# A change to a kernel

A Trainium2 kernel in raw Bass. Each change is traced through the code before it is run; then its result is given, and at the end why.

## The inputs

From the reference program:

~~~python
kernel_name = 'mk_prb_d2_jaxref_r8_e65a12'
~~~

The reference program's inputs, by name, type and shape:

~~~text
L0_attn_hidden_states: float32 [4, 256, 256]
L0_attn_q_a_w: float32 [192, 256]
L0_attn_q_a_ln_w: float32 [192]
L0_attn_q_a_ln_b: float32 [192]
L0_attn_q_b_w: float32 [2048, 192]
L0_attn_q_rope_w: float32 [1024, 192]
L0_attn_kv_a_w: float32 [128, 256]
L0_attn_kv_a_ln_w: float32 [64]
L0_attn_kv_a_ln_b: float32 [64]
L0_attn_kv_b_w: float32 [4096, 64]
L0_attn_o_w: float32 [256, 2048]
L0_ffn_w_norm: float32 [256]
L0_ffn_w_router: float32 [256, 32]
L0_ffn_w_gate: float32 [32, 256, 176]
L0_ffn_w_up: float32 [32, 256, 176]
L0_ffn_w_down: float32 [32, 176, 256]
L0_ffn_sw_gate: float32 [256, 704]
L0_ffn_sw_up: float32 [256, 704]
L0_ffn_sw_down: float32 [704, 256]
L0_ffn_w_shared_gate: float32 [256, 1]
L1_attn_Wq: float32 [256, 256]
L1_attn_Wk: float32 [256, 256]
L1_attn_Wv: float32 [256, 256]
L1_attn_Wo: float32 [256, 256]
L1_attn_o_norm_w: float32 [16]
L1_ffn_Wg: float32 [8, 256]
L1_ffn_W1: float32 [896, 256]
L1_ffn_W2: float32 [256, 896]
L1_ffn_W3: float32 [896, 256]
L1_ffn_A1: float32 [8, 32, 256]
L1_ffn_B1: float32 [8, 896, 32]
L1_ffn_A2: float32 [8, 32, 896]
L1_ffn_B2: float32 [8, 256, 32]
L1_ffn_A3: float32 [8, 32, 256]
L1_ffn_B3: float32 [8, 896, 32]
~~~

## The kernel

This version passes the check below. Parts that the changes do not touch are left out, as marked.

~~~python
from contextlib import ExitStack
import numpy as np
import concourse.bass as bass
from concourse import mybir
F32 = mybir.dt.float32
F32R = mybir.dt.float32r
BF16 = mybir.dt.bfloat16
U32 = mybir.dt.uint32
ALU = mybir.AluOpType
ACT = mybir.ActivationFunctionType
AX = mybir.AxisListType
P = 128
B, S, D = 4, 256, 256
TOK = B * S
NT = TOK // P
QT = S // P
KD = D // P
H0, QL, KVL, DN, DR, DV = 16, 192, 64, 128, 64, 128
PAIRS = H0 // 2
UNITS = 2 * B
LATW = QL + KVL + 2 * DR
E0, TOPK0, F0, FS, CAP = 32, 4, 176, 704, 128
FH = F0 // 2
NF = -(-FS // P)
SETS = 2
EPP = 5
LOOPED = PAIRS - 2
TURNS = {(0, 0): 0, (1, 2): 1, (3, 1): 2, (4, 2): 3, (6, 1): 4}
GATES = {(0, 2): 0, (2, 1): 1, (4, 0): 2, (5, 2): 3, (7, 1): 4}
HIDDEN = {(0, 2): 0, (2, 1): 1, (4, 1): 2, (5, 2): 3, (7, 1): 4}
FIRST_ROWS, FIRST_GATE, FIRST_HIDDEN = (6, 1), (7, 1), (7, 1)
assert EPP * LOOPED == E0 - 2
H1, CHUNK, TOPK1 = 16, 32, 4
D1 = D // H1
NB = S // CHUNK
GROUPS = 8
HG = H1 // 2
F1, E1, R1 = 896, 8, 32
ER = E1 * R1
NF1 = F1 // P
CH = 512
BIG = 1e30
HUGE = 3e38
def columns(spec):
    at, out = 0, {}
    for name, n in spec:
        out[name] = (at, n)
        at += n
    return out, at
CF, CF_N = columns([("ident", P), ("q_even", S), ("q_odd", S), ("q_sin", S), ("k_cos", QT * DR), ("k_sin", QT * DR),
# ... lines 51 to 53 left out
CB, CB_N = columns([("ident", P), ("before", P), ("ones", P), ("causal", P)])
BC, BC_N = columns([("lat_w", QL + KVL), ("lat_b", QL + KVL), ("w_norm", D), ("o_norm", D1)])
SMALL = 2304
REGIONS = (SMALL, 4 * NT * D, 18432, 6672, 6400)
ROUNDED = 3 * 2 * TOK
SB_COLS = CF_N + BC_N + NT * D + sum(REGIONS)
def tables():
    cf = np.zeros((P, CF_N), np.float32)
    cb = np.zeros((P, CB_N), np.float32)
    def put(name, a):
        at, n = CF[name]
        cf[:, at:at + n] = np.asarray(a, np.float32).reshape(P, n)
    def putb(name, a):
        at, n = CB[name]
        cb[:, at:at + n] = a
# ... lines 69 to 82 left out
    put("iota", np.tile(np.arange(E0), (P, 1)))
# ... lines 84 to 87 left out
    put("sin1", np.concatenate([-s1, s1], -1).reshape(QT, P, D1).transpose(1, 0, 2))
    own = np.arange(S)[:, None] // CHUNK
    n = np.arange(NB)[None, :]
    def rows(a):
        return np.repeat(a.reshape(QT, P, 1, NB), H1, 2).transpose(1, 0, 2, 3)
# ... lines 93 to 95 left out
    put("later", np.tile(NB - 1 - np.arange(NB), (P, 1)))
    mine = (i[:, None] // D1 == np.arange(HG)[None, :]).astype(np.float32)
    put("head_mean", mine / CHUNK)
    put("head_scale", -mine * D1 ** -0.5)
    put("eps_norm", np.full((P, 1), 1e-5))
    putb("ident", np.eye(P))
    putb("before", i[:, None] < i[None, :])
    putb("ones", 1.0)
    putb("causal", np.where(i[None, :] > i[:, None], BIG, 0.0))
    return cf, cb.astype(mybir.dt.np(BF16))
def lay_out(a):
    f = {k: np.asarray(v) for k, v in a.items()}
    def tiles(w):
        return w.reshape(-1, P, w.shape[1]).transpose(1, 0, 2)
    def rep(*v):
        return np.tile(np.concatenate(v)[None, :], (P, 1))
    def swap(w):
        return np.concatenate([w[..., DR // 2:, :], w[..., :DR // 2, :]], -2)
# ... lines 114 to 148 left out
    def __init__(self, whole, at, n):
        self.whole, self.at, self.end = whole, at, at + n
    def take(self, *shape):
        n = int(np.prod(shape))
        assert self.at + n <= self.end, "the strip is full"
        ap = self.whole[:, self.at:self.at + n]
        self.at += n
        if len(shape) == 2:
            return ap.rearrange("p (a b) -> p a b", b=shape[1])
        if len(shape) == 3:
            return ap.rearrange("p (a b c) -> p a b c", b=shape[1], c=shape[2])
        return ap
    def take_b(self, *shape):
        n = int(np.prod(shape))
        ap = self.take(n // 2).bitcast(BF16)
        if len(shape) == 2:
            return ap.rearrange("p (a b) -> p a b", b=shape[1])
        if len(shape) == 3:
            return ap.rearrange("p (a b c) -> p a b c", b=shape[1], c=shape[2])
        return ap
def along(ap, *dims):
    for at, n in dims:
        ap = ap.unsqueeze(at)
        shape = list(ap.shape)
        shape[at] = n
        ap = ap.broadcast_to(shape)
    return ap
def at_least(eng, sem, n):
    if not isinstance(n, int) or n > 0:
        eng.wait_ge(sem, n)
def program(nc, t, y):
    ctx = ExitStack()
    with ctx:
        def sem(name):
            return ctx.enter_context(nc.semaphore(name))
        sb = ctx.enter_context(nc.sbuf_tensor("sb", [P, SB_COLS], F32))
        rd = ctx.enter_context(nc.sbuf_tensor("rounded", [P, ROUNDED], F32))
        cb = ctx.enter_context(nc.sbuf_tensor("cb", [P, CB_N], BF16))
        bank = [ctx.enter_context(nc.psum_tensor(f"bank{i}", [P, 512], F32)) for i in range(8)]
# ... lines 188 to 196 left out
        def strip(region):
            return Strip(region, 0, region.shape[1])
        def table(name, *shape):
            at, n = CF[name]
            ap = cf[:, at:at + n]
            if len(shape) == 2:
                return ap.rearrange("p (a b) -> p a b", b=shape[1])
            return ap
        def row(name):
            at, n = BC[name]
            return rows[:, at:at + n]
        def tableb(name):
            at, n = CB[name]
            return cb[:, at:at + n]
# ... lines 211 to 331 left out
        buf = nc.dram_tensor("expert_in", [E0 * CAP, D], F32).ap()
        res = nc.dram_tensor("expert_out", [E0 * CAP, D], F32).ap()
# ... lines 334 to 362 left out
            sem(n) for n in ("at_s", "at_min", "at_exp", "at_inv", "at_norm", "at_t", "at_tout", "at_pv", "at_ctx"))
        op_mm, op_add = sem("op_mm"), sem("op_add")
        l1_sd = sem("l1_sd")
        w3_in, b13_in, w2_in = sem("w3_in"), sem("b13_in"), sem("w2_in")
        qkv_mm, rope_mul, rope_add, v_out, qkT_mm, qkT_out = (
            sem(n) for n in ("qkv_mm", "rope_mul", "rope_add", "v_out", "qkT_mm", "qkT_out"))
        kmean_set, kmean_done, blk_mm, blk_step = (sem(n) for n in ("kmean_set", "kmean_done", "blk_mm", "blk_step"))
        blk_beats, blk_count, rest_beats, rest_count = (
            sem(n) for n in ("blk_beats", "blk_count", "rest_beats", "rest_count"))
        r1_step, r1_sub, r1_exp, r1_own, r1_share = (sem(n) for n in ("r1_step", "r1_sub", "r1_exp", "r1_own", "r1_share"))
        fill_mm, fill_out, step_mask, low_rank = (sem(n) for n in ("fill_mm", "fill_out", "step_mask", "low_rank"))
        bl_q, bl_bias, bl_s, bl_min, bl_exp, bl_inv, bl_t, bl_tout, bl_v, bl_o = (
            sem(n) for n in ("bl_q", "bl_bias", "bl_s", "bl_min", "bl_exp", "bl_inv", "bl_t", "bl_tout", "bl_v", "bl_o"))
        on_sq, on_step, on_sd, on_done = (sem(n) for n in ("on_sq", "on_step", "on_sd", "on_done"))
        f_mm, f_silu, f_h, f_x, f_x2, f_a2, f_am2, f_down = (
            sem(n) for n in ("f_mm", "f_silu", "f_h", "f_x", "f_x2", "f_a2", "f_am2", "f_down"))
        y_done, stored = sem("y_done"), sem("stored")
        def r(ap):
            return ap.bitcast(F32R)
        def merged(w):
            return w.rearrange("p (h c) -> p h c", h=2)[:, :, 0:DR]
        def rope(w):
            return w.rearrange("p (h c) -> p h c", h=2)[:, :, DR:3 * DR]
        def fills():
            out = [("low", j, h, c) for j in range(2) for h in range(2) for c in range(TOK // CH)]
            out += [("mask", k, h, c) for k in range(2) for h in range(2) for c in range(TOK // CH)]
            return out + [("share", k, 0, c) for k in range(2) for c in range(TOK // CH)]
        def turn_bank(g):
            return g % 4 if g < 8 else (2 if g < 12 else 6) + g % 2
        def uses():
            out = [(0, 0)]
            for f in range(1, NF1):
                out += [(f, 0), (f - 1, 1)]
            return out + [(NF1 - 1, 1)]
        first_heads, rest_heads = slice(0, QT * H1), slice(QT * H1, NT * H1)
        def compare(eng, heads, beats, step, d):
            eng.tensor_tensor(beats[d - 1], score_blk[:, heads, 0:NB - d], score_blk[:, heads, d:NB], ALU.is_ge)\
                .then_inc(step, 1)
        def count(eng, heads, beats, compared, step):
            ranks = rank.rearrange("p t (h n) -> p (t h) n", n=NB)[:, heads, :]
            for d in range(1, NB):
                eng.wait_ge(compared, d)
                eng.tensor_tensor(ranks[:, :, d:NB], ranks[:, :, d:NB], beats[d - 1], ALU.add).then_inc(step, 1)
                eng.wait_ge(step, 2 * d - 1)
                eng.tensor_tensor(ranks[:, :, 0:NB - d], ranks[:, :, 0:NB - d], beats[d - 1], ALU.subtract)\
                    .then_inc(step, 1)
                eng.wait_ge(step, 2 * d)
        block = ctx.enter_context(nc.Block())
        @block.sync
        def _(sp):
            x_t = t["x"].rearrange("(t p) d -> p t d", p=P)
            for i in range(4):
                sp.dma_start(acc[:, 2 * i:2 * i + 2, :], x_t[:, 2 * i:2 * i + 2, :]).then_inc(x_in[i], 16)
            sp.dma_start(cf, t["consts"]).then_inc(cf_in, 16)
            sp.dma_start(rows, t["rows"]).then_inc(rows_in, 16)
# ... lines 418 to 422 left out
            def expert_gate_up(e, s):
                sp.dma_start(w_gu[s], t["w_gate_up"][bass.ds(e, 1)].rearrange("o p k n -> p (o k) n"))\
                    .then_inc(ew_in[s], 16)
            def expert_down(e, s):
                sp.dma_start(w_dn[s][0:FH], t["w_down"][bass.ds(e, 1)].rearrange("o p k n -> p (o k) n"))\
                    .then_inc(ed_in[s], 16)
            def expert_rows(e, s):
                sp.dma_start(xe[:, s, :], buf[bass.ds(e * CAP, CAP), :]).then_inc(eb_in[s], 16)
# ... lines 431 to 435 left out
            def pair_weights(p, i):
                rows_r = t["w_rope"][bass.ds(p, 1)].rearrange("o l g c -> l (o g c)")
                sp.dma_start(w_pair[i], t["w_pair"][bass.ds(p, 1)].rearrange("o p n -> p (o n)")).then_inc(pair_in[i], 16)
                sp.dma_start(rope_raw[i][:, 0, :], rows_r[0:P]).then_inc(pair_in[i], 16)
                for a in (0, QL - P):
                    sp.dma_start(rope_raw[i][a:a + QL - P, 1, :], rows_r[P:QL]).then_inc(pair_in[i], 16)
# ... lines 442 to 447 left out
            def next_experts(base, odd):
                for j in range(EPP):
                    e, s = base + j, (odd + j) % SETS
                    sp.wait_ge(ex_g, e + 1)
                    expert_rows(e + SETS, s)
                    expert_gate_up(e + SETS, s)
                    sp.wait_ge(ex_done, e + 1)
                    expert_down(e + SETS, s)
# ... lines 456 to 472 left out
            sp.dma_start(b13, t["b13"]).then_inc(b13_in, 16)
            sp.wait_ge(bl_q, GROUPS * HG)
            sp.wait_ge(bl_s, GROUPS * HG)
            for dst, name in ((w2, "w2"), (a2, "a2"), (b2, "b2")):
                sp.dma_start(dst, t[name]).then_inc(w2_in, 16)
# ... lines 478 to 482 left out
        def _(pool):
# ... lines 484 to 487 left out
            for u in range(2 * NF):
                pool.wait_ge(sh_act, 2 * u + 2)
                pool.tensor_tensor(hT[:, u // 2, (u % 2) * CH:(u % 2 + 1) * CH], sgate[:, u % 2, :], sup[:, u % 2, :],
                                   ALU.mult).then_inc(sh_h, 1)
            def split_rope(i, before):
                pool.wait_ge(pair_in[i], 64 * before + 64)
                nothing = zeros.rearrange("p (g c) -> p g c", g=2)
                for k, hi, lo in ((0, w_hi[i], w_lo[i]), (1, w_rhi[i], w_rlo[i])):
                    raw = rope_raw[i][:, k, :].rearrange("p (g c) -> p g c", g=2)
                    pool.tensor_tensor(r(rope(hi)), raw, nothing, ALU.add).then_inc(rope_split, 1)
                for n, (k, hi, lo) in enumerate(((0, w_hi[i], w_lo[i]), (1, w_rhi[i], w_rlo[i]))):
                    raw = rope_raw[i][:, k, :].rearrange("p (g c) -> p g c", g=2)
                    pool.wait_ge(rope_split, 4 * (2 * before + i) + 1 + n)
                    pool.tensor_tensor(r(rope(lo)), raw, rope(hi), ALU.subtract).then_inc(rope_split, 1)
            for p in range(2):
# ... lines 503 to 509 left out
            pool.sem_inc(ye_free, SETS)
            def store(e, s, before):
                pool.wait_ge(ex_y, e + 1)
                pool.dma_start(res[bass.ds(e * CAP, CAP), :], ye[:, s, :]).then_inc(y_stored[s], 16)
                pool.wait_ge(y_stored[s], 16 * before + 16)
                pool.sem_inc(ye_free, 1)
            with pool.Fori(0, LOOPED // 2) as i:
# ... lines 517 to 546 left out
        def _(act):
# ... lines 548 to 551 left out
            def turned_copy(g, dst):
                act.wait_ge(turned, g + 1)
                act.activation(dst[:, :, (g % 4) * 2 * P:(g % 4 + 1) * 2 * P],
                               bank[turn_bank(g)][:, :].rearrange("p (k n) -> p k n", k=KD), ACT.Copy)\
                    .then_inc(turned_out, 1)
# ... lines 557 to 574 left out
            def expert_tanh(e, s):
                act.wait_ge(ex_g, e + 1)
                act.activation(e_act[0:FH, s], bank[1][0:FH, 0:2 * P].rearrange("p (f n) -> p f n", f=2), ACT.Tanh,
                               scale=0.5).then_inc(ex_act, 1)
            def experts_in(u, base, odd, count=EPP):
                for place in range(3):
                    j = GATES.get((u, place), count)
                    if j < count:
                        expert_tanh(base + j + 1, (odd + j + 1) % 2)
            def unit(p, u):
                g = UNITS * p + u
                copy_probsT(act, g - 3, (u - 3) % 4)
                act.wait_ge(at_min, g + 1)
                at_least(act, at_t, g - 3)
                for q in range(QT):
                    act.activation(probs[:, u % 4, q, :], bank[3 + u % 2][:, q * S:(q + 1) * S], ACT.Exp, scale=-1.0,
                                   bias=row_min[:, u % 4, q:q + 1], accum_out=row_sum[:, u % 4, q:q + 1])\
                        .then_inc(at_exp, 1)
            def copy_probsT(act, g, slot):
                if isinstance(g, int) and g < 0:
                    return
                act.wait_ge(at_t, g + 1)
                at_least(act, at_pv, g - 1)
                act.activation(probsT[:, slot % 2], bank[5 + slot % 2][:, :].rearrange("p (a b) -> p a b", a=QT), ACT.Copy)\
                    .then_inc(at_tout, 1)
# ... lines 600 to 611 left out
                copy_probsT(act, g, g % 4)
            act.wait_ge(cf_in, 16)
            for i in range(NT):
                act.wait_ge(ln_mv, NT + i + 1)
                act.activation(sd[:, i:i + 1], mv[:, i, 1:2], ACT.Sqrt, bias=table("eps_norm")).then_inc(l1_sd, 1)
                if i in (3, 5, 7):
                    turned_copy(8 + (i - 3) // 2, x1T)
            for i in range(NT):
                if i == 4:
                    turned_copy(11, x1T)
                act.wait_ge(qkv_mm, i + 1)
                src = bank[5 + 2 * (i % 2)]
                act.activation(v_tok[:, i, :], src[:, 0:D], ACT.Copy)
                act.activation(logit1[:, i, :], src[:, D:D + E1], ACT.Copy).then_inc(v_out, 1)
            for i in range(NT):
                act.wait_ge(qkT_mm, i + 1)
                act.activation(qkT[:, :, i * P:(i + 1) * P], bank[i % 4][:, :].rearrange("p (a n) -> p a n", a=4), ACT.Copy)\
                    .then_inc(qkT_out, 1)
            act.wait_ge(r1_sub, 1)
            act.activation(expo1, logit1, ACT.Exp).then_inc(r1_exp, 1)
            for n, (what, j, h, c) in enumerate(fills()):
                act.wait_ge(fill_mm, n + 1)
                cols = slice(c * CH, (c + 1) * CH)
                dst = {"low": am_step[j][:, h, cols], "mask": r((first_maskT, second_maskT)[j][:, h, cols]),
                       "share": shareT[:, j, cols]}[what]
                act.activation(dst, bank[4 + n % 4][:, :], ACT.Copy).then_inc(fill_out, 1)
            def unit1(g, u):
                copy_probs1T(g - 2, (u - 2) % HG)
                act.wait_ge(bl_min, 2 * g + 2)
                at_least(act, bl_t, g - 3)
                at_least(act, bl_inv, g - 3)
                for q, (a, b) in enumerate(((0, P), (P, 3 * P))):
                    act.activation(probs1[:, u % 4, a:b], masked[:, u % 4, a:b], ACT.Exp, scale=-1.0,
                                   bias=row_min[:, u % 4, q:q + 1], accum_out=row_sum[:, u % 4, q:q + 1])\
                        .then_inc(bl_exp, 1)
            def copy_probs1T(g, u):
                if isinstance(g, int) and g < 0:
                    return
                act.wait_ge(bl_t, g + 1)
                at_least(act, bl_v, g - 1)
                act.activation(probs1T[:, u % 2, :], bank[5 + u % 2][:, 0:3 * P], ACT.Copy).then_inc(bl_tout, 1)
            for u in range(HG):
                unit1(u, u)
            with act.Fori(0, GROUPS // 2 - 1) as i:
                for k in range(2):
                    for u in range(HG):
                        unit1(HG * (2 * i + 1 + k) + u, u)
            for u in range(HG):
                unit1(HG * (GROUPS - 1) + u, u)
            for g in range(GROUPS * HG - 2, GROUPS * HG):
                copy_probs1T(g, g % HG)
            act.wait_ge(bl_o, GROUPS * HG)
            act.activation(squares, o_tok.rearrange("p t (h d) -> p (t h) d", d=D1), ACT.Square).then_inc(on_sq, 1)
            act.wait_ge(on_step, 2)
            act.activation(o_sd, o_var, ACT.Sqrt).then_inc(on_sd, 1)
            m = 0
            for c in range(TOK // CH):
                for n, (f, k) in enumerate(uses()):
                    act.wait_ge(f_mm, m + 1)
                    at_least(act, f_x, m - 1)
                    act.activation(f_act[:, m % 2, :], bank[2 * (f % 3)][:, :], ACT.Silu).then_inc(f_silu, 1)
                    m += 1
                    if c == 0 and n == 4:
                        for g in range(12, 16):
                            turned_copy(g, oT)
        @block.vector
        def _(dve):
            for i in range(NT):
                dve.wait_ge(x_in[i // 2], 16)
                dve.bn_stats(stats[:, i, :], acc[:, i, :]).then_inc(ln_stats, 1)
            for i in range(NT):
                dve.wait_ge(ln_stats, i + 1)
                dve.bn_aggr(mv[:, i, :], stats[:, i, :]).then_inc(ln_mv, 1)
            dve.wait_ge(ln_mv, NT)
            dve.tensor_scalar(var, mv[:, :, 1], 1e-5, None, ALU.add).then_inc(ln_var, 1)
            dve.wait_ge(ln_sd, 1)
            dve.reciprocal(rstd, sd).then_inc(ln_rstd, 1)
# ... lines 689 to 813 left out
            def rows_out(s):
                dve.tensor_copy(xeT[s], bank[1][:, 0:KD * P].rearrange("p (k n) -> p k n", k=KD)).then_inc(ex_tout, 1)
            def results_out(e, s, rows):
                dve.wait_ge(ex_done, e + 1)
                dve.wait_ge(ye_free, e + 1)
                dve.tensor_copy(ye[:, s, :], bank[1][:, KD * P:KD * P + D]).then_inc(ex_y, 1)
                if rows:
                    rows_out(1 - s)
            def hidden(e, s):
                dve.wait_ge(ex_act, e + 1)
                gate_up = bank[1][0:FH, :].rearrange("p (j f n) -> p j f n", j=2, f=2)
                dve.scalar_tensor_tensor(e_gu[0:FH, s], e_act[0:FH, s], 1.0, gate_up[:, 0], ALU.add, ALU.mult)\
                    .then_inc(ex_gu, 1)
                dve.wait_ge(ex_gu, e + 1)
                dve.scalar_tensor_tensor(e_hid[0:FH, s], e_gu[0:FH, s], 0.5, gate_up[:, 1], ALU.mult, ALU.mult)\
                    .then_inc(ex_h, 1)
            def experts_in(u, place, base, odd, count=EPP):
                j = TURNS.get((u, place), EPP)
                if j <= count and j < EPP:
                    results_out(base + j, (odd + j) % 2, j < count)
                j = HIDDEN.get((u, place), count)
                if j < count:
                    hidden(base + j + 1, (odd + j + 1) % 2)
            def effective_qk(p, i):
                dve.wait_ge(at_m, 2 * p + 1)
                at_least(dve, at_q, 6 * (p - 1))
                m = bank[0][:, :].rearrange("p (h k n) -> p h k n", h=2, k=2)[:, :, :, 0:KVL]
                for k, hi in ((0, w_hi[i]), (1, w_rhi[i])):
                    dve.tensor_copy(r(merged(hi)), m[:, :, k]).then_inc(at_split, 1)
                for k, hi, lo in ((0, w_hi[i], w_lo[i]), (1, w_rhi[i], w_rlo[i])):
                    dve.wait_ge(at_split, 2 * p + 1 + k)
                    ins = dve.tensor_tensor(r(merged(lo)), m[:, :, k], merged(hi), ALU.subtract)
                ins.then_inc(at_eff, 1)
            def effective_vo(p, where):
                dve.wait_ge(at_m, 2 * p + 2)
                for h in range(2):
                    rows_h = slice(h * KVL, (h + 1) * KVL)
                    ins = dve.tensor_copy(w_vo[rows_h, bass.ds(p, 1), :], where[rows_h, h * D:(h + 1) * D].unsqueeze(1))
                ins.then_inc(at_eff, 1)
# ... lines 853 to 868 left out
            def minimum(g, u):
                dve.wait_ge(at_s, g + 1)
                at_least(dve, at_exp, 2 * g - 6)
                dve.tensor_reduce(row_min[:, u % 4, :], bank[3 + u % 2][:, :].rearrange("p (q n) -> p q n", q=QT),
                                  AX.X, ALU.min).then_inc(at_min, 1)
            def normalise(g, u):
                dve.wait_ge(at_exp, 2 * g + 2)
                dve.reciprocal(row_inv[:, u % 4, :], row_sum[:, u % 4, :]).then_inc(at_inv, 1)
                dve.wait_ge(at_inv, g + 1)
                for q in range(QT):
                    ins = dve.tensor_scalar(probs[:, u % 4, q, :], probs[:, u % 4, q, :], row_inv[:, u % 4, q:q + 1], None,
                                            ALU.mult)
                ins.then_inc(at_norm, 1)
            def context(g, p, u):
                dve.wait_ge(at_pv, g + 1)
                b, h = u // 2, u % 2
                dve.tensor_copy(ctxT[h * KVL:(h + 1) * KVL, bass.ds(p, 1), b * S:(b + 1) * S],
                                bank[2 + 5 * h][0:KVL, 0:S].unsqueeze(1)).then_inc(at_ctx, 1)
# ... lines 887 to 904 left out
            def first_expert(u, place):
                if (u, place) == FIRST_ROWS:
                    dve.wait_ge(ex_t, 1)
                    rows_out(0)
                if (u, place) == FIRST_HIDDEN:
                    hidden(0, 0)
# ... lines 911 to 920 left out
            G = PAIRS * UNITS
# ... lines 922 to 925 left out
            def normal1(i):
                dve.wait_ge(l1_sd, i + 1)
                dve.reciprocal(rstd[:, i:i + 1], sd[:, i:i + 1]).then_inc(ln_rstd, 1)
                dve.wait_ge(ln_rstd, i + 2)
                dve.tensor_scalar(xn1[:, i, :], acc[:, i, :], mv[:, i, 0:1], rstd[:, i:i + 1], ALU.subtract, ALU.mult)\
                    .then_inc(xn_done, 1)
# ... lines 932 to 967 left out
            dve.wait_ge(qkT_out, NT)
            dve.tensor_reduce(kblock, qkT[:, 2:4, :].rearrange("p k (n c) -> p k n c", c=CHUNK), AX.X, ALU.add)\
                .then_inc(kmean_done, 1)
            dve.wait_ge(kmean_done, 1)
# ... lines 972 to 1014 left out
                compare(dve, first_heads, beats_first, blk_beats, d)
            count(dve, first_heads, beats_first, blk_beats, blk_count)
            def own_queries(G, b, k, u):
                at_least(dve, bl_s, HG * (G - 1))
                dve.tensor_scalar(q_head[k][:, u, :], qkT[:, k, bass.ds(b * S, S)], table("head_scale")[:, u:u + 1], None,
                                  ALU.mult).then_inc(bl_q, 1)
            def own_bias(G, b, k):
                at_least(dve, bl_min, 2 * HG * (G - 1))
                if not (isinstance(b, int) and b == 0):
                    dve.wait_ge(rest_count, 2 * (NB - 1))
                half = slice(k * HG * NB, (k + 1) * HG * NB)
                dve.tensor_scalar(bias_g[:, k], rank[:, bass.ds(QT * b, QT), half], TOPK1 - 0.5, BIG, ALU.is_gt, ALU.mult)\
                    .then_inc(bl_bias, 1)
                dve.wait_ge(bl_bias, 2 * G + 1)
                by_head = bias_g[:, k].rearrange("p q (u n) -> p q u n", n=NB)
                dve.tensor_tensor(by_head, by_head,
                                  along(table("future", QT, NB), (2, HG)), ALU.max)\
                    .then_inc(bl_bias, 1)
            def masked_minimum(g, G, k, u, meanwhile):
                dve.wait_ge(bl_s, g + 1)
                dve.wait_ge(bl_bias, 2 * G + 2)
                at_least(dve, bl_exp, 2 * g - 6)
                meanwhile()
                for q, (a, b) in enumerate(((0, P), (P, 3 * P))):
                    n = (b - a) // CHUNK
                    dve.tensor_tensor_reduce(
                        masked[:, u % 4, a:b].rearrange("p (n c) -> p n c", c=CHUNK),
                        bank[3 + u % 2][:, a:b].rearrange("p (n c) -> p n c", c=CHUNK),
                        along(bias_g[:, k, q, u * NB:u * NB + n], (2, CHUNK)), 1.0, HUGE, ALU.add, ALU.min,
                        row_min[:, u % 4, q:q + 1]).then_inc(bl_min, 1)
            def inverse(g, u):
                dve.wait_ge(bl_exp, 2 * g + 2)
                at_least(dve, bl_o, g - 3)
                dve.reciprocal(row_inv[:, u % 4, :], row_sum[:, u % 4, :]).then_inc(bl_inv, 1)
            def head_out(g, b, k, u):
                dve.wait_ge(bl_v, g + 1)
                dve.wait_ge(bl_inv, g + 1)
                h = (k * HG + u) * D1
                dve.tensor_tensor(o_tok[:, bass.ds(QT * b, QT), h:h + D1],
                                  bank[2 + 5 * (u % 2)][:, 0:2 * P].rearrange("p (q n) -> p q n", q=QT)[:, :, u * D1:(u + 1) * D1],
                                  along(row_inv[:, u % 4, :], (2, D1)), ALU.mult).then_inc(bl_o, 1)
            def group(G, b, k, before, after):
                if after is not None:
                    own_bias(G + 1, after, 1 - k)
                for u in range(HG):
                    g = HG * G + u
                    masked_minimum(g, G, k, u, lambda: own_queries(G + 1, after, 1 - k, u) if after is not None else None)
                    if u >= 4:
                        head_out(g - 4, b, k, u - 4)
                    elif before is not None:
                        head_out(g - 4, before, 1 - k, u + 4)
                    if u >= 2 or before is not None:
                        inverse(g - 2, (u - 2) % HG)
                    if before is None and u < NB - 1:
                        compare(dve, rest_heads, beats_rest, rest_beats, u + 1)
            own_bias(0, 0, 0)
            for u in range(HG):
                own_queries(0, 0, 0, u)
            group(0, 0, 0, None, 0)
            with dve.Fori(0, GROUPS // 2 - 1) as i:
                group(2 * i + 1, i, 1, i, i + 1)
                group(2 * i + 2, i + 1, 0, i, i + 1)
            group(GROUPS - 1, B - 1, 1, B - 1, None)
            G = GROUPS * HG
            inverse(G - 2, HG - 2)
            inverse(G - 1, HG - 1)
            for g in range(G - 4, G):
                head_out(g, B - 1, 1, g % HG)
            o_heads = o_tok.rearrange("p t (h d) -> p (t h) d", d=D1)
            o_var_f, o_inv_f = o_var.rearrange("p t h -> p (t h)"), o_inv.rearrange("p t h -> p (t h)")
            dve.wait_ge(on_sq, 1)
            dve.tensor_reduce(o_var_f, squares, AX.X, ALU.add).then_inc(on_step, 1)
            dve.wait_ge(on_step, 1)
            dve.tensor_scalar(o_var, o_var, 1.0 / D1, 1e-6, ALU.mult, ALU.add).then_inc(on_step, 1)
            dve.wait_ge(on_sd, 1)
            dve.reciprocal(o_inv, o_sd).then_inc(on_step, 1)
            dve.wait_ge(on_step, 3)
            dve.tensor_tensor(o_heads, o_heads, along(o_inv_f, (2, D1)), ALU.mult).then_inc(on_step, 1)
            dve.wait_ge(on_step, 4)
            dve.tensor_tensor(o_heads, o_heads, along(row("o_norm"), (1, NT * H1)), ALU.mult).then_inc(on_done, 2)
            m = 0
            for c in range(TOK // CH):
                cols = slice(c * CH, (c + 1) * CH)
                for f, k in uses():
                    dve.wait_ge(f_silu, m + 1)
                    dve.tensor_tensor(f_act[:, m % 2, :], f_act[:, m % 2, :], bank[2 * (f % 3) + 1][:, :], ALU.mult)\
                        .then_inc(f_h, 1)
                    dve.wait_ge(f_h, m + 1)
                    if k == 0:
                        at_least(dve, f_a2, c)
                        dve.tensor_tensor(h_first[:, f, :], f_act[:, m % 2, :], shareT[:, 0, cols], ALU.mult)\
                            .then_inc(f_x, 1)
                    else:
                        at_least(dve, f_down, 4 * c)
                        dve.tensor_tensor(h_both[:, f, :], f_act[:, m % 2, :], shareT[:, 1, cols], ALU.mult)\
# ... lines 1110 to 1126 left out
        def _(pe):
            def turn(g, src, ready):
                pe.wait_ge(ready, 2 * (g % 4) + 2)
                at_least(pe, turned_out, g - 3)
                for k in range(KD):
                    for i in range(2):
                        mm = pe.transpose(bank[g % 4][:, (2 * k + i) * P:(2 * k + i + 1) * P],
                                          src[:, 2 * (g % 4) + i, k * P:(k + 1) * P], ident)
                mm.then_inc(turned, 1)
# ... lines 1136 to 1155 left out
            def shared_up(u):
                f, c = u // 2, u % 2
                at_least(pe, sh_act, 2 * u - 2)
                for j in range(2):
                    for k in range(KD):
                        mm = pe.matmul(bank[2 * (u % 2) + j][:, :],
                                       sw_up[:, k, (j * NF + f) * P:(j * NF + f + 1) * P],
                                       x2T[:, k, c * CH:(c + 1) * CH], start=(k == 0), stop=(k == KD - 1))
                mm.then_inc(sh_mm, 1)
            def latents_turn(i):
                at_least(pe, latT_out, 5 * (i - 1))
                dst = bank[4 + i % 2][:, :].rearrange("p (a n) -> p a n", a=4)
                pe.transpose(dst[:, 0, :], lat[:, i, 0:P], ident)
                pe.transpose(dst[:, 1, :], kv_tok[:, i, 0:2 * KVL], ident)
                pe.transpose(dst[:, 2, :], kv_tok[:, i, KVL:3 * KVL], ident)
                pe.transpose(dst[:, 3, :], lat[:, i, P:QL + QL - P], ident).then_inc(latT_mm, 1)
            pe.wait_ge(up_in, 16)
            for u in range(2 * NF):
# ... lines 1174 to 1177 left out
                if u == 7:
                    pe.wait_ge(rt_mask, 1)
                    pe.wait_ge(cb_in, 16)
                    pe.matmul(bank[6][:, 0:NT * E0], tableb("before"), maskb.rearrange("p t e -> p (t e)"),
                              start=True, stop=False, skip_group_check=True)
                    for i in range(NT - 1):
# ... lines 1184 to 1190 left out
            for i in range(NT):
# ... lines 1192 to 1195 left out
                mm.then_inc(sh_down, 1)
            def rows_turn(s, before):
                pe.wait_ge(eb_in[s], 16 * before + 16)
                for k in range(KD):
                    mm = pe.transpose(bank[1][:, k * P:(k + 1) * P], xe[:, s, k * P:(k + 1) * P], ident)
                return mm
            def gate_up(e, s, before):
                pe.wait_ge(ex_tout, e + 1)
                pe.wait_ge(ew_in[s], 16 * before + 16)
                for j in range(4):
                    for k in range(KD):
                        mm = pe.matmul(bank[1][0:FH, j * P:(j + 1) * P], w_gu[s][:, k, j * FH:(j + 1) * FH],
                                       xeT[s][:, k, :], start=(k == 0), stop=(k == KD - 1))
                mm.then_inc(ex_g, 1)
            def down(e, s, before):
                pe.wait_ge(ed_in[s], 16 * before + 16)
                for f in range(2):
                    mm = pe.matmul(bank[1][:, KD * P:KD * P + D], e_hid[0:FH, s, f, :], w_dn[s][0:FH, f, :],
                                   start=(f == 0), stop=(f == 1))
                mm.then_inc(ex_done, 1)
            def experts_in(u, place, base, before, odd, count=EPP):
                j = TURNS.get((u, place), EPP)
                if j <= count and j < EPP:
                    pe.wait_ge(ex_h, base + j + 1)
                    if j < count:
                        rows_turn((odd + j + 1) % 2, before + (odd + j + 1) // 2)
                    down(base + j, (odd + j) % 2, before + (odd + j) // 2)
                j = GATES.get((u, place), count)
                if j < count:
                    gate_up(base + j + 1, (odd + j + 1) % 2, before + (odd + j + 1) // 2)
            def first_expert(u, place):
                if (u, place) == FIRST_ROWS:
                    rows_turn(0, 0).then_inc(ex_t, 1)
                if (u, place) == FIRST_GATE:
                    gate_up(0, 0, 0)
            def merge_qk(p, i, turn_):
                pe.wait_ge(pair_in[i], 64 * turn_ + 64)
                at_least(pe, at_qrope, 6 * p)
                for h in range(2):
                    for k in range(2):
                        mm = pe.matmul(bank[0][:, (2 * h + k) * P:(2 * h + k + 1) * P], w_q[i][:, h, k * P:(k + 1) * P],
                                       w_vk[i][:, h, KVL:3 * KVL], start=True, stop=True)
                mm.then_inc(at_m, 1)
            def merge_vo(p, i, where):
                for h in range(2):
                    mm = pe.matmul(where[:, h * D:(h + 1) * D], w_vk[i][:, h, h * KVL:h * KVL + 2 * KVL], w_o[i][:, h, :],
                                   start=True, stop=True)
                mm.then_inc(at_m, 1)
            def project(p, m, i, where):
                c, part = m // 3, (2, 0, 1)[m % 3]
                if m == 0:
                    pe.wait_ge(rope_split, 4 * p + 4)
                half, cols = slice(c * CH, (c + 1) * CH), slice(part * P, (part + 1) * P)
                terms = ((w_hi, q_hi), (w_hi, q_lo), (w_lo, q_hi), (w_rhi, q_rest), (w_rlo, q_rest))
                for n, (w, q) in enumerate(terms):
                    mm = pe.matmul(where[:, :], r(w[i][:, cols]), r(q[:, half]), start=(n == 0), stop=(n == len(terms) - 1))
                mm.then_inc(at_q, 1)
            def scores(g, p, u, i):
                b, h = u // 2, u % 2
                pe.wait_ge(at_qe, 4 * p + 2 * (b // 2) + 2)
                at_least(pe, at_exp, 2 * g - 2)
                for q in range(QT):
                    mm = pe.matmul(bank[3 + u % 2][:, q * S:(q + 1) * S],
                                   qb[i][:, h, b * S + q * P:b * S + (q + 1) * P], keys[:, h, b * S:(b + 1) * S],
                                   start=True, stop=True)
                mm.then_inc(at_s, 1)
            def probs_turn(g, u):
                pe.wait_ge(at_norm, g + 1)
                at_least(pe, at_tout, g - 1)
                dst = bank[5 + u % 2][:, :].rearrange("p (k n) -> p k n", k=QT)
                for k in range(QT):
                    for q in range(QT):
                        mm = pe.transpose(dst[:, k, q * P:(q + 1) * P], probs[:, u % 4, q, k * P:(k + 1) * P], ident)
                mm.then_inc(at_t, 1)
            def values(g, u):
                b, h = u // 2, u % 2
                pe.wait_ge(at_tout, g + 1)
                at_least(pe, at_ctx, g - 1)
                for k in range(QT):
                    mm = pe.matmul(bank[2 + 5 * h][0:KVL, 0:S], kv_tok[:, QT * b + k, 0:KVL],
                                   probsT[:, u % 2, k, :], start=(k == 0), stop=(k == QT - 1))
                mm.then_inc(at_pv, 1)
# ... lines 1278 to 1314 left out
            G = PAIRS * UNITS
# ... lines 1316 to 1320 left out
            def turn1(g, src, ready, n):
                pe.wait_ge(ready, n)
                at_least(pe, turned_out, g - 1)
                for k in range(KD):
                    for i in range(2):
                        mm = pe.transpose(bank[turn_bank(g)][:, (2 * k + i) * P:(2 * k + i + 1) * P],
                                          src[:, 2 * (g % 4) + i, k * P:(k + 1) * P], ident)
                mm.then_inc(turned, 1)
# ... lines 1329 to 1358 left out
            pe.wait_ge(v_out, NT)
            for n, (what, j, h, c) in enumerate(fills()):
                if n == 4:
                    pe.wait_ge(kmean_done, 1 + KD * HG)
                    for i in range(NT):
                        for k in range(KD):
                            mm = pe.matmul(bank[i // 4][:, (i % 4) * P:(i % 4 + 1) * P], qkT[:, k, i * P:(i + 1) * P],
                                           kmean[:, k, i // QT, :], start=(k == 0), stop=(k == KD - 1))
                        mm.then_inc(blk_mm, 1)
                at_least(pe, fill_out, n - 3)
                dst = bank[4 + n % 4]
                if what == "low":
                    for k in range(KD):
                        mm = pe.matmul(dst[:, :], a13[:, k, j * ER + h * P:j * ER + (h + 1) * P],
                                       x1T[:, k, c * CH:(c + 1) * CH], start=(k == 0), stop=(k == KD - 1))
                elif what == "mask":
                    pe.wait_ge(r1_own, NT * j + 4 * c + 4)
                    for i in range(4):
                        mm = pe.matmul(dst[:, i * P:(i + 1) * P], expert_of[j][:, 4 * c + i, h * P:(h + 1) * P], identb,
                                       start=True, stop=True)
                else:
                    pe.wait_ge(r1_share, 4 * (n - 16) + 4)
                    for i in range(4):
                        mm = pe.transpose(dst[:, i * P:(i + 1) * P], share_rep[:, 4 * (n - 16) + i, :], ident)
                mm.then_inc(fill_mm, 1)
            def scores1(g, b, k, u):
                pe.wait_ge(bl_q, g + 1)
                at_least(pe, bl_min, 2 * g - 2)
                dst = bank[3 + u % 2]
                keys = qkT[:, 2 + k, bass.ds(b * S, S)]
                pe.matmul(dst[:, 0:P], q_head[k][:, u, 0:P], qkT[:, 2 + k, bass.ds(b * S, P)], start=True, stop=False,
                          skip_group_check=True)
                pe.matmul(dst[:, 0:P], identb, tableb("causal"), start=False, stop=True, skip_group_check=True)
                pe.matmul(dst[:, P:3 * P], q_head[k][:, u, P:S], keys, start=True, stop=False, skip_group_check=True)
                pe.matmul(dst[:, 2 * P:3 * P], identb, tableb("causal"), start=False, stop=True, skip_group_check=True)\
                    .then_inc(bl_s, 1)
            def probs1_turn(g, u):
                pe.wait_ge(bl_exp, 2 * g + 2)
                at_least(pe, bl_tout, g - 1)
                for j in range(3):
                    mm = pe.transpose(bank[5 + u % 2][:, j * P:(j + 1) * P], probs1[:, u % 4, j * P:(j + 1) * P], ident)
                mm.then_inc(bl_t, 1)
            def values1(g, b, k, u):
                pe.wait_ge(bl_tout, g + 1)
                at_least(pe, bl_o, g - 1)
                dst = bank[2 + 5 * (u % 2)]
                v = [v_tok[:, bass.ds(QT * b + j, 1), k * P:(k + 1) * P].rearrange("p o n -> p (o n)") for j in range(QT)]
                pe.matmul(dst[:, 0:P], probs1T[:, u % 2, 0:P], v[0], start=True, stop=True)
                pe.matmul(dst[:, P:2 * P], probs1T[:, u % 2, P:2 * P], v[0], start=True, stop=False)
                pe.matmul(dst[:, P:2 * P], probs1T[:, u % 2, 2 * P:3 * P], v[1], start=False, stop=True).then_inc(bl_v, 1)
            def group(G, b, k, before):
                for u in range(HG):
                    g = HG * G + u
                    scores1(g, b, k, u)
                    if u >= 2:
                        probs1_turn(g - 2, u - 2)
                    elif before is not None:
                        probs1_turn(g - 2, u + HG - 2)
                    if u >= 3:
                        values1(g - 3, b, k, u - 3)
                    elif before is not None:
                        values1(g - 3, before, 1 - k, u + HG - 3)
            pe.wait_ge(fill_out, len(fills()))
            group(0, 0, 0, None)
            with pe.Fori(0, GROUPS // 2 - 1) as i:
                group(2 * i + 1, i, 1, i)
                group(2 * i + 2, i + 1, 0, i)
            group(GROUPS - 1, B - 1, 1, B - 1)
            G = GROUPS * HG
            probs1_turn(G - 2, HG - 2)
            values1(G - 3, B - 1, 1, HG - 3)
            probs1_turn(G - 1, HG - 1)
            values1(G - 2, B - 1, 1, HG - 2)
            values1(G - 1, B - 1, 1, HG - 1)
            def hidden1(f, c, m):
                at_least(pe, f_h, m)
                for j in range(2):
                    dst, a = bank[2 * (f % 3) + j], j * F1 + f * P
                    for k in range(KD):
                        pe.matmul(dst[:, :], w13[:, k, a:a + P], x1T[:, k, c * CH:(c + 1) * CH], start=(k == 0), stop=False,
                                  skip_group_check=True)
                    for h in range(2):
                        mm = pe.matmul(dst[:, :], b13[:, h, a:a + P], am_first[j][:, h, c * CH:(c + 1) * CH],
                                       start=False, stop=(h == 1), skip_group_check=True)
                mm.then_inc(f_mm, 1)
            def hidden2(f, c, m):
                pe.wait_ge(f_h, m)
                for j in range(2):
                    dst, a = bank[2 * (f % 3) + j], j * F1 + f * P
                    for h in range(2):
                        mm = pe.matmul(dst[:, :], b13[:, h, a:a + P], am_step[j][:, h, c * CH:(c + 1) * CH],
                                       start=False, stop=(h == 1), skip_group_check=True)
                mm.then_inc(f_mm, 1)
            pe.wait_ge(low_rank, 4)
            pe.wait_ge(b13_in, 16)
            pe.wait_ge(bl_o, GROUPS * HG)
            m = 0
            for c in range(TOK // CH):
                if c:
                    pe.wait_ge(y_done, 4 * c)
                done = {}
# ... lines 1460 to 1491 left out
def kernel(**inputs):
    import concourse.bacc as bacc
    from concourse.bass_utils import run_bass_kernel_spmd
    arrays = lay_out(inputs)
    nc = bacc.Bacc("TRN2", target_bir_lowering=False, num_devices=1)
    t = {name: nc.dram_tensor(f"in_{name}", a.shape, mybir.dt.from_np(a.dtype), kind="ExternalInput").ap()
         for name, a in arrays.items()}
    y = nc.dram_tensor("out", (TOK, D), F32, kind="ExternalOutput").ap()
    program(nc, t, y)
    r = run_bass_kernel_spmd(nc, [{f"in_{name}": a for name, a in arrays.items()}], core_ids=[0])
    return r.results[0]["out"].reshape(B, S, D)
~~~

## The check

Each version is built for the chip and then run in the instruction-level simulator with its race detector on. The run must end, and the outputs must be finite and agree with the reference within bounds. A version can fail by a data race, a semaphore race, a deadlock, NaN or inf, wrong values, a read of memory that it has not written, or a refusal by the build. The simulator fills memory that was never written with NaN and refuses most reads of bytes that still belong to an earlier tile.

## Change 1, to the kernel above

~~~diff
--- before.py
+++ after.py
@@ -387,6 +387,7 @@
             out = [("low", j, h, c) for j in range(2) for h in range(2) for c in range(TOK // CH)]
             out += [("mask", k, h, c) for k in range(2) for h in range(2) for c in range(TOK // CH)]
             return out + [("share", k, 0, c) for k in range(2) for c in range(TOK // CH)]
+        score_bank = [bank[i] for i in (3, 4, 0, 1)]
         def turn_bank(g):
             return g % 4 if g < 8 else (2 if g < 12 else 6) + g % 2
         def uses():
@@ -636,7 +637,7 @@
                        "share": shareT[:, j, cols]}[what]
                 act.activation(dst, bank[4 + n % 4][:, :], ACT.Copy).then_inc(fill_out, 1)
             def unit1(g, u):
-                copy_probs1T(g - 2, (u - 2) % HG)
+                copy_probs1T(g - 3, (u - 3) % HG)
                 act.wait_ge(bl_min, 2 * g + 2)
                 at_least(act, bl_t, g - 3)
                 at_least(act, bl_inv, g - 3)
@@ -658,7 +659,7 @@
                         unit1(HG * (2 * i + 1 + k) + u, u)
             for u in range(HG):
                 unit1(HG * (GROUPS - 1) + u, u)
-            for g in range(GROUPS * HG - 2, GROUPS * HG):
+            for g in range(GROUPS * HG - 3, GROUPS * HG):
                 copy_probs1T(g, g % HG)
             act.wait_ge(bl_o, GROUPS * HG)
             act.activation(squares, o_tok.rearrange("p t (h d) -> p (t h) d", d=D1), ACT.Square).then_inc(on_sq, 1)
@@ -1039,7 +1040,7 @@
                     n = (b - a) // CHUNK
                     dve.tensor_tensor_reduce(
                         masked[:, u % 4, a:b].rearrange("p (n c) -> p n c", c=CHUNK),
-                        bank[3 + u % 2][:, a:b].rearrange("p (n c) -> p n c", c=CHUNK),
+                        score_bank[u % 4][:, a:b].rearrange("p (n c) -> p n c", c=CHUNK),
                         along(bias_g[:, k, q, u * NB:u * NB + n], (2, CHUNK)), 1.0, HUGE, ALU.add, ALU.min,
                         row_min[:, u % 4, q:q + 1]).then_inc(bl_min, 1)
             def inverse(g, u):
@@ -1059,10 +1060,10 @@
                 for u in range(HG):
                     g = HG * G + u
                     masked_minimum(g, G, k, u, lambda: own_queries(G + 1, after, 1 - k, u) if after is not None else None)
-                    if u >= 4:
-                        head_out(g - 4, b, k, u - 4)
+                    if u >= 5:
+                        head_out(g - 5, b, k, u - 5)
                     elif before is not None:
-                        head_out(g - 4, before, 1 - k, u + 4)
+                        head_out(g - 5, before, 1 - k, u + HG - 5)
                     if u >= 2 or before is not None:
                         inverse(g - 2, (u - 2) % HG)
                     if before is None and u < NB - 1:
@@ -1076,10 +1077,10 @@
                 group(2 * i + 2, i + 1, 0, i, i + 1)
             group(GROUPS - 1, B - 1, 1, B - 1, None)
             G = GROUPS * HG
-            inverse(G - 2, HG - 2)
-            inverse(G - 1, HG - 1)
-            for g in range(G - 4, G):
-                head_out(g, B - 1, 1, g % HG)
+            for g in range(G, G + 5):
+                head_out(g - 5, B - 1, 1, (g - 5) % HG)
+                if g < G + 2:
+                    inverse(g - 2, (g - 2) % HG)
             o_heads = o_tok.rearrange("p t (h d) -> p (t h) d", d=D1)
             o_var_f, o_inv_f = o_var.rearrange("p t h -> p (t h)"), o_inv.rearrange("p t h -> p (t h)")
             dve.wait_ge(on_sq, 1)
@@ -1383,8 +1384,8 @@
                 mm.then_inc(fill_mm, 1)
             def scores1(g, b, k, u):
                 pe.wait_ge(bl_q, g + 1)
-                at_least(pe, bl_min, 2 * g - 2)
-                dst = bank[3 + u % 2]
+                at_least(pe, bl_min, 2 * g - 6)
+                dst = score_bank[u % 4]
                 keys = qkT[:, 2 + k, bass.ds(b * S, S)]
                 pe.matmul(dst[:, 0:P], q_head[k][:, u, 0:P], qkT[:, 2 + k, bass.ds(b * S, P)], start=True, stop=False,
                           skip_group_check=True)
@@ -1410,14 +1411,14 @@
                 for u in range(HG):
                     g = HG * G + u
                     scores1(g, b, k, u)
-                    if u >= 2:
-                        probs1_turn(g - 2, u - 2)
+                    if u >= 3:
+                        probs1_turn(g - 3, u - 3)
                     elif before is not None:
-                        probs1_turn(g - 2, u + HG - 2)
-                    if u >= 3:
-                        values1(g - 3, b, k, u - 3)
+                        probs1_turn(g - 3, u + HG - 3)
+                    if u >= 4:
+                        values1(g - 4, b, k, u - 4)
                     elif before is not None:
-                        values1(g - 3, before, 1 - k, u + HG - 3)
+                        values1(g - 4, before, 1 - k, u + HG - 4)
             pe.wait_ge(fill_out, len(fills()))
             group(0, 0, 0, None)
             with pe.Fori(0, GROUPS // 2 - 1) as i:
@@ -1425,11 +1426,10 @@
                 group(2 * i + 2, i + 1, 0, i)
             group(GROUPS - 1, B - 1, 1, B - 1)
             G = GROUPS * HG
-            probs1_turn(G - 2, HG - 2)
-            values1(G - 3, B - 1, 1, HG - 3)
-            probs1_turn(G - 1, HG - 1)
-            values1(G - 2, B - 1, 1, HG - 2)
-            values1(G - 1, B - 1, 1, HG - 1)
+            for g in range(G, G + 4):
+                if g < G + 3:
+                    probs1_turn(g - 3, (g - 3) % HG)
+                values1(g - 4, B - 1, 1, (g - 4) % HG)
             def hidden1(f, c, m):
                 at_least(pe, f_h, m)
                 for j in range(2):
~~~

### Trace

1. The diff, in order.
- `score_bank` is a new list: banks 3, 4, 0, 1.
- ACT `unit1`: the transposed-probability copy moves from g-2 to g-3. The ACT tail copies three items instead of two.
- DVE `masked_minimum` reads `score_bank[u % 4]`.
- DVE `group`: `head_out` moves from g-4 to g-5. The DVE tail becomes one loop that interleaves `inverse`.
- PE `scores1`: its `bl_min` wait goes from 2g-2 to 2g-6, and its destination is `score_bank[u % 4]`.
- PE `group`: `probs1_turn` moves to g-3 and `values1` to g-4. The PE tail becomes a loop.

2. Score banks: can `scores1(g)` overwrite a bank that DVE still reads? HG is 8, so u%4 equals g%4, and item g reuses the bank of item g-4. Each minimum adds 2 to `bl_min` (q = 0, 1), so item g-4 finished means 2(g-3) = 2g-6, exactly the new wait. At g=4 the wait is 2 (item 0, bank 3), at g=10 it is 14 (item 6, bank 0), at g=63 it is 120 (item 59, bank 1). The reader waits `bl_s` at g+1, which sits on the last matmul of the item. PE and DVE therefore never share a bank. The footprint is 384 fp32 columns, inside one bank. The second `start=True` clears bits only after the 0:P pair is finished, and 2P:3P then accumulates on bits set by the third matmul.

3. Who else uses banks 0 and 1? Before: `qkT_mm` outputs in bank[i % 4], copied out by ACT, then the block-score matmuls in bank[i // 4], that is 0 and 1. Their reader is in the left-out DVE lines. `scores1(2)` needs `bl_q` >= 3, incremented by `own_queries(0, 0, 0, 2)`, which DVE issues after all the left-out lines ahead of `count` and after `count`. `count` ends on `eng.wait_ge(step, 2 * d)`. `compare` needs `score_blk`, whose 128 heads × 8 blocks are 1024 columns, too many for one 512-column bank tensor, so it is a staged copy. `compare(dve, rest_heads, ...)` inside `group` has no wait of its own for that copy, so any such wait precedes `group`. No later printed DVE line reads the block scores from banks 0 or 1, and Pool cannot read PSUM. The exact waits of the staging are left out; what is printed supports the order.

4. Are banks 0 and 1 touched by others during the loop? `values1` uses 2 and 7, `probs1_turn` 5 and 6, the fills 4 to 7. Later `hidden1` writes banks 0 to 5, after `pe.wait_ge(bl_o, GROUPS * HG)`; 64 head outputs imply all minima are done. `turn_bank(12..15)` is 6 or 7. Bank 4 holds fills, covered by `pe.wait_ge(fill_out, len(fills()))`; bank 3 was last used for qkT, copied before the fills proceed.

5. ACT buffers. `unit1(g)` copies item h=g-3, waiting `bl_t` >= h+1 and `bl_v` >= h-1. The slot h%2 of `probs1T` was last read by `values1(h-2)`, count h-1: exact. `(u - 3) % HG` keeps parity, for instance u=0 gives 5 and g=8 gives item 5. The exponent writes `probs1` slot g%4 after `bl_t` >= g-3, so `probs1_turn(g-4)` is done; `row_sum` is covered by `bl_inv` >= g-3. For g = 0, 1, 2 the copy returns early, since these are integers; inside the `Fori` g starts at 8. The tail copies 61, 62, 63, following 60 in `unit1(63)`: 64 copies in total.

6. DVE slots. Is `row_inv` overwritten before the later `head_out` reads it? Trip g does `head_out(g-5)`, then `inverse(g-2)`. The slot (g-2)%4 last belonged to item g-6, whose head output was issued in trip g-1. The wait inside `inverse` is `bl_o` >= (g-2)-3 = g-5, so outputs 0..g-6 have completed. At g=8: inverse(6) writes slot 2, item 2 went out in trip 7, wait 3. Item g-5's own slot is next written by inverse(g-1) in trip g+1, with wait g-4. `head_out(g-5)` waits `bl_inv` >= g-4, met by trip g-3. All four slots suffice. `masked` and `row_min` still wait `bl_exp` >= 2g-6, meaning exponent g-4.

7. Indices at group borders. `head_out` at u=0..4 with `before` gives u+3 = 3..7; at u>=5 it gives 0..2. In group 2i+1 (batch i, k=1) the predecessor is batch i, k=0; in 2i+2 it is batch i, k=1. Both match `before` and `1 - k`. PE `values1` at u=0..3 gives 4..7, `probs1_turn` at u=0..2 gives 5..7. Group 0 begins at u=5, 4 and 3 with no negative items. Item parity chooses banks 2/7 and 5/6 consistently.

8. PE output banks. `probs1_turn(h)` waits `bl_tout` >= h-1, so copy h-2 has emptied its bank. `values1(h)` waits `bl_tout` >= h+1 and `bl_o` >= h-1, so the reader of h-2 is done. These relations are relative to the item and survive the shift.

9. Is there a wait cycle in steady state? PE trip g needs minimum g-4, exponent g-3, copies g-5 and g-4, and head output g-6. Copy g-4 is at the start of ACT `unit1(g-1)` and needs turn g-4, done in PE trip g-1, plus `bl_v` g-5, whose value matmul is in trip g-2. Exponent g-3 needs minimum g-3, from DVE trip g-3, and `bl_inv` g-6, from DVE trip g-5. Head output g-6 is in DVE trip g-1, needing scores g-1 and values g-6 (PE trip g-2). The `inverse(g-3)` of DVE trip g-1 needs exponent g-3, whose preceding copy g-6 needs turn g-6 in PE trip g-3. DVE's minimum g needs only scores g, issued first in PE trip g. Every edge points backwards.

10. Does the tail close? PE ends trip 63 with turn 60 and values 59. The loop 64..67 gives turns 61, 62, 63 and values 60..63. DVE ends trip 63 with output 58 and inverse 61. Its tail runs output 59, inverse 62, output 60, inverse 63, outputs 61..63. Output 60 stands before inverse 63: values 60 needs copy 60 (in `unit1(63)`, turn 60 from PE trip 63) and `bl_o` >= 59, already met by output 58. PE first issues turn 61, needing exponent 61 and copy 59; neither depends on inverse 63. Of `bl_inv`, exponent 63 needs only 60. Values 63 needs `bl_o` 62, reached by output 61. No stall. Totals stay at 64, and 128 for `bl_exp` and `bl_min`.

11. Queries and bias. PE may run farther ahead, but `own_queries(G+1)` waits `bl_s` >= 8G before rewriting the buffer last read by group G-1, and `own_bias(G+1)` waits `bl_min` >= 16G. Both are unaffected. SP's load of `w2` waits for all 64 `bl_q` and `bl_s`, so no query or key read remains. Earlier score issue releases no printed item-slot buffer whose last use those counts guarded: items 62 and 63 were still unread in the old order too.

12. Weighing: no fault was found. The riskiest new access is the write of block-score banks 0 and 1 at items 2 and 3; `pe.wait_ge(bl_q, g + 1)` behind DVE's `count` orders it, with the staging lines unseen. Slot reuse is closed by `at_least(pe, bl_min, 2 * g - 6)`. The forecast is a pass.

Verdict before the run: it passes the check (chance of passing: 91 in 100).

### Result

The version passed the check.

## Why change 1 passed

A near version deadlocked:

~~~text
DeadlockException: Deadlock detected!
simulate(): machine quiescent with 18 timeline(s) still parked — deadlock:
  Core 0: DVE waits for an instruction of its own.
  The program has branches, so an instruction said to be still to come may never run.
  Core 0: DVE is stuck at I-4233 (Reciprocal, kernel.py:1049): bl_o (Sem236) is 59 and must be >= 60. DVE I-4236 (TensorTensor, kernel.py:1054) would add 1, but comes 2 instructions after this wait, on the same engine; 4 more instructions would add to it.
[cut]
~~~

From that version to this one:

~~~diff
--- before.py
+++ after.py
@@ -1078,8 +1078,8 @@
             group(GROUPS - 1, B - 1, 1, B - 1, None)
             G = GROUPS * HG
-            inverse(G - 2, HG - 2)
-            inverse(G - 1, HG - 1)
-            for g in range(G - 5, G):
-                head_out(g, B - 1, 1, g % HG)
+            for g in range(G, G + 5):
+                head_out(g - 5, B - 1, 1, (g - 5) % HG)
+                if g < G + 2:
+                    inverse(g - 2, (g - 2) % HG)
             o_heads = o_tok.rearrange("p t (h d) -> p (t h) d", d=D1)
             o_var_f, o_inv_f = o_var.rearrange("p t h -> p (t h)"), o_inv.rearrange("p t h -> p (t h)")
~~~

The place most easily broken is the end of the DVE stream. `inverse(g, u)` waits with `at_least(dve, bl_o, g - 3)`, because `row_inv` has four slots. `inverse(63)` therefore needs `bl_o` at 60, meaning outputs 0 to 59.

With `head_out(g - 5, ...)`, trip 63 ends at output 58, which leaves `bl_o` at 59. That satisfies `inverse(62)`, which needs 59, but not `inverse(63)`. The near version issued both inverses before output 59. Its message shows exactly this: a Reciprocal stuck with `bl_o` at 59 and needing 60, while the TensorTensor that would add 1 is behind it on DVE, with four more after it. These are outputs 59 to 63.

The new tail runs `head_out(g - 5, ...)` before `inverse(g - 2, ...)`: output 59, inverse 62, output 60, inverse 63, then outputs 61 to 63. The count is already 60 after output 59. In the kernel before the change, the lag of four put output 59 inside trip 63, so the two inverses could stand first.

The deciding rule comes from the code and the message: a wait must not need an increment that comes later on the same in-order engine. The score banks also hold, through `at_least(pe, bl_min, 2 * g - 6)`.

On a chip. No chip run of this version is shown, and a pass in the simulator leaves that open.

The trace in hindsight. The forecast was right. Step 10 decided it by ordering the tail. It placed output 60 before inverse 63 but never stated that inverse 63 needs `bl_o` at 60, which output 59 supplies.

Step 4 says bank 3 was "copied before the fills proceed"; the printed waits guarantee that only from `n == 4`, through `kmean_done`, not for the first four fills.

Step 11 rested on an unseen layout for `w2`. At the last score its "items 62 and 63" is short: turns 61 to 63 were outstanding before, 60 to 63 now. The pass settles that doubt for the simulator, as it does step 3's left-out staging of the block scores. Step 9 says minimum g "needs only scores g"; `masked_minimum` also waits for `bl_bias` and for `bl_exp` at 2g-6, which is exponent g-4. That edge also points backwards, so its conclusion stands. The other recounted numbers hold.

To carry over. When a software pipeline's consumer is delayed by one item, recount every slot-reuse wait in the hand-written tail against the increments already issued on that same engine, and check that the consumer it needs stands before it.
